# A change to a kernel

A Trainium2 kernel in raw Bass. Each change is traced through the code before it is run; then its result is given, and at the end why.

## The inputs

From the reference program:

~~~python
kernel_name = 'mk_decoder_postln_d1_seqx_r4_8dabd5'
~~~

The reference program's inputs, by name, type and shape:

~~~text
x: float32 [8, 256, 256]
ctx_1024: float32 [8, 120, 256]
mask_BxS2_if0: int32 [8, 120]
L0_attn_Wq: float32 [256, 256]
L0_attn_Wk: float32 [256, 256]
L0_attn_Wv: float32 [256, 256]
L0_attn_Wb: float32 [256, 4]
L0_attn_conv_q_w: float32 [256, 4]
L0_attn_conv_k_w: float32 [256, 4]
L0_attn_conv_v_w: float32 [256, 4]
L0_attn_ms_w3: float32 [256, 3]
L0_attn_ms_w15: float32 [256, 15]
L0_attn_ms_w31: float32 [256, 31]
L0_attn_kernel_mix_w: float32 [192, 64]
L0_attn_channel_mixer_w: float32 [256, 256]
L0_attn_fusion_w1: float32 [268, 512]
L0_attn_fusion_b1: float32 [512]
L0_attn_fusion_w2: float32 [512, 12]
L0_attn_fusion_b2: float32 [12]
L0_attn_o_norm_w: float32 [64]
L0_attn_Wo: float32 [256, 256]
L0_xattn_Wk: float32 [256, 256]
L0_xattn_bk: float32 [256]
L0_xattn_Wv: float32 [256, 256]
L0_xattn_bv: float32 [256]
L0_xattn_Wq: float32 [256, 256]
L0_xattn_bq: float32 [256]
L0_xattn_Woff: float32 [80, 256]
L0_xattn_boff: float32 [80]
L0_xattn_Wo: float32 [256, 256]
L0_xattn_bo: float32 [256]
L0_ffn_w_router: float32 [256, 8]
L0_ffn_w1: float32 [8, 256, 1024]
L0_ffn_b1: float32 [8, 1024]
L0_ffn_w2: float32 [8, 1024, 256]
L0_ffn_b2: float32 [8, 256]
~~~

## The kernel

This version passes the check below. Parts that the changes do not touch are left out, as marked.

~~~python
from contextlib import ExitStack
import concourse.bass as bass
from concourse import mybir
P = 128
B, T, D = 8, 256, 256
NC = T // P
H, HD = 4, 64
S2 = 120
XH, XD, NK = 16, 16, 5
E, TOPK, HID = 8, 2, 1024
CAP = int(1.5 * 4 * 512 * TOPK / E)
NT = CAP // P
# ... lines 13 to 15 left out
(M_DIAG8, M_IN32, M_IN128, M_DIAG8T, M_IN32T, M_IN128T, M_INCL, M_EYE, M_BEFORE, M_ONES) = range(10)
NMASK = 10
ROUND = 1.5 * 2.0 ** 23
# ... lines 19 to 22 left out
TAP_AT = {tap: n for n, tap in enumerate(TAP_ORDER)}
INVERSE = ["gram", "gramT", "P2", "P2T", "P4", "T2T", "T8T", "T8", "W", "WT", "W2", "U", "T32T",
           "T32", "Y", "YT", "Y2", "V", "TT", "aT"]
F_USES = ["k_proj", "v_proj", "q_proj"]
A_USES = (["sums", "k_tok", "v_tok", "k_chan"]
          + [f"{s}{c}" for s in INVERSE for c in range(NC)]
          + ["u0", "wT1", "S0", "o0", "u1", "o1"]
          + ["mix", "ms", "statT", "hid0", "hid1", "logit", "oT", "attn"])
B_USES = (["Kt", "Vt", "x1T", "Qc", "off0", "off1", "Qt"]
          + [f"dist{k}{half}_{j}" for k in range(NK) for half in range(2) for j in range(XH // 4)])
R_USES = ["ctxT", "xout", "x2T", "route", "pos"]
G_USES = [f"gather{k}_{c}" for k in range(NK) for c in range(NC)]
C_USES = ([f"xeT{j}" for j in range(NT // 2)] + [f"h{m}{a}" for m in range(HID // P) for a in "ab"]
# ... lines 36 to 42 stand in the diff
    res=1, x2_out=16, slot_out=16, gate_out=16, scatter=64,
    w_in0=32, w_in1=32, be_in0=32, be_in1=32, xe_in0=16, xe_in1=16, y_out=16,
    f_in0=48, f_in1=48, row_in0=64, row_in1=64, mix=4, fvar=4, frs=1, fo=2, out_done=16,
)
LATE = ["u0", "S0", "u1", "o1", "mix", "ms", "statT", "hid", "logit", "fuse", "gate", "rms", "oT",
        "attn", "norm"]
SEGMENTS = dict(
    A=["sums", "k_tok", "k_chan"] + INVERSE + LATE,
    B=(["tables", "x1T", "Qc", "off", "mod", "Qt", "first0", "first1"]
       + [f"{part}{k}{half}" for k in range(NK) for half in range(2)
# ... lines 53 to 67 stand in the diff
            for at, segment in zip(BESIDE[name], SEGMENTS[name]) if at == n]
def run(**stages):
    ahead = {name: next(stages[name]) for name in stages}
    for name, segment in order(list(stages)):
        if name in stages and ahead[name] == segment:
# ... lines 73 to 77 left out
def total(name, i, k):
    return i * PER[name] + k
def bank_ring(ctx, nc, name, uses, banks):
    return dict(
        use={u: n for n, u in enumerate(uses)}, uses=len(uses), banks=banks,
# ... lines 83 to 89 left out
def was_read(ring, use):
    return ring["read"][place(ring, use)[0]]
def wait_read(ring, eng, i, *uses):
    last = {}
    for b, n in [place(ring, u) for u in uses]:
        last[b] = max(n, last[b]) if b in last else n
    for b in last:
        eng.wait_ge(ring["read"][b], i * ring["per"][b] + last[b] + 1)
# ... lines 98 to 102 left out
def wait_filled(ring, eng, i, use):
    eng.wait_ge(ring["filled"], i * ring["uses"] + ring["use"][use] + 1)
    return bank_of(ring, use)
def wait_filled_before(ring, eng, i):
    at_least(eng, ring["filled"], i * ring["uses"])
def decoder_layer(nc, x_tok, xT, ctxT, mask, wqkv, wb, convw, msw, kmix, cmix, fw1, fw1s, fb1, fw2,
# ... lines 109 to 119 left out
    with ctx:
        phase1 = ExitStack()
        def keep(name, shape, dt=f32):
            return ctx.enter_context(nc.sbuf_tensor(name, shape, dt))
        def sb(name, shape, dt=f32):
            return phase1.enter_context(nc.sbuf_tensor(name, shape, dt))
        sem = {n: ctx.enter_context(nc.semaphore(n)) for n in PER}
# ... lines 127 to 130 left out
        psum = [ctx.enter_context(nc.psum_tensor(f"bank{b}", [P, 512], f32)) for b in range(8)]
        F = bank_ring(ctx, nc, "F", F_USES, psum[3:4])
        A = bank_ring(ctx, nc, "A", A_USES, psum[0:3])
        R = bank_ring(ctx, nc, "R", R_USES, psum[3:4])
        Bk = bank_ring(ctx, nc, "B", B_USES, psum[4:6])
# ... lines 136 to 183 left out
        XT = [[sb(f"XT{s}_{c}", [P, H, P]) for s in range(3)] for c in range(NC)]
        W = [[sb(f"W{s}_{c}", [P, H, P]) for s in range(3)] for c in range(NC)]
        Ta = [sb(f"Ta{c}", [P, H, P]) for c in range(NC)]
        Tb = [sb(f"Tb{c}", [P, H, P]) for c in range(NC)]
        Tn = [sb(f"Tn{c}", [P, H, P]) for c in range(NC)]
# ... lines 189 to 193 left out
        S_sb = sb("S", [P, H, HD])
# ... lines 195 to 221 left out
        Lb = sb("L", [96, 1])
        rL = sb("rL", [96, 1])
        x1T = sb("x1T", [P, 2, T])
        QT = sb("QT", [P, 2, T])
        Qs = sb("Qs", [P, NC, D])
        ixp = sb("ixp", [97, 3, T], bf16)
        tab = sb("tab", [S2, XH, 2, XD])
        nhat = [sb(f"nhat{j}", [S2, XH // 2, T]) for j in range(2)]
        loc = nhat[1][0:96, 0:3, :]
        tmp = nhat[1][0:96, 3:6, :]
        gs = sb("gs", [P, NC, 2 + NK, XH, XD])
        prod = [sb(f"prod{j}", [P, NC, XH, XD]) for j in range(2)]
# ... lines 234 to 237 left out
        av = gs[:, :, 2:, :, :]
# ... lines 239 to 279 left out
        b1_sb = [ctx.enter_context(nc.sbuf_tensor(f"b1_{j}", [P, HID // P], f32)) for j in range(2)]
# ... lines 281 to 292 left out
        def mask4(m):
            return mk[:, m, :].unsqueeze(1).broadcast_to([P, H, P])
# ... lines 295 to 314 left out
        def _(sp):
# ... lines 316 to 320 left out
            def a_loads(i):
                wait_filled_before(A, sp, i)
                sp.dma_start(xTf_sb[:, :, :], xT[i, :, :, :]).then_inc(sem["xTf_in"], 16)
                at_least(sp, sem["x1"], i * PER["x1"])
                sp.dma_start(xt_sb[:, :, :], x_tok[i, :, :, :]).then_inc(sem["xt_in"], 16)
            def b_loads(i):
                if not (isinstance(i, int) and i == 0):
                    wait_filled(Bk, sp, i - 1, "Vt")
                sp.dma_start(ctxT_sb[:, :, :], ctxT[i, :, :, :]).then_inc(sem["ctx_in"], 16)
                at_least(sp, sem["ixp"], i * PER["ixp"])
                sp.dma_start(mask_sb[:, :], mask[i, :].partition_broadcast(96))\
                    .then_inc(sem["mask_in"], 16)
            def stores(i):
                sp.wait_ge(sem["x2"], total("x2", i, 2))
                sp.dma_start(x2_dram[i, :, :, :], x2[:, :, :]).then_inc(sem["x2_out"], 16)
                sp.wait_ge(sem["slots"], total("slots", i, PER["slots"]))
# ... lines 337 to 371 left out
            sp.wait_ge(sem["scatter"], B * PER["scatter"])
            sp.wait_ge(sem["gate_out"], B * PER["gate_out"])
            sp.wait_ge(sem["slot_out"], B * PER["slot_out"])
            sp.wait_ge(sem["x2_out"], B * PER["x2_out"])
# ... lines 376 to 394 left out
            def d_store(i, j):
                sp.wait_ge(sem["fo"], (i + 1) * PER["fo"])
# ... lines 397 to 405 left out
            sp.wait_ge(sem["out_done"], B * PER["out_done"])
        @block.tensor
        def _(pe):
# ... lines 409 to 441 left out
            def per_head(i, use, lhsT, rhs, after=()):
                bank = take(A, pe, i, use, *after)
                for h in range(H):
                    if rhs is None:
                        last = turn(bank[:, h * P:(h + 1) * P], lhsT(h))
                    else:
                        last = mm(bank[:, h * P:(h + 1) * P], lhsT(h), rhs(h))
                last.then_inc(A["filled"], 1)
            def stage_f(i):
# ... lines 451 to 454 left out
                chan_product(F, i, "k_proj", wqkv_sb[:, 1, :, :], xT_sb)
                yield "v"
                chan_product(F, i, "v_proj", wqkv_sb[:, 2, :, :], xT_sb)
                yield "q"
                chan_product(F, i, "q_proj", wqkv_sb[:, 0, :, :], xT_sb)
            def stage_a(i):
# ... lines 461 to 481 left out
                steps = {
                    "gram": lambda c: per_head(i, f"gram{c}", lambda h: kz[:, h // 2, h % 2, chunk(c)],
                                               lambda h: kz[:, h // 2, h % 2, chunk(c)],
                                               ["k_chan"]),
# ... lines 486 to 498 stand in the diff
                                              lambda h: Tb[c][:, h, :], [f"P4{c}", f"T2T{c}"]),
                    "T8": lambda c: per_head(i, f"T8{c}", lambda h: Ta[c][:, h, :], None,
                                             [f"T8T{c}"]),
                    "aT": lambda c: per_head(i, f"aT{c}", lambda h: kz[:, h // 2, h % 2, chunk(c)],
                                             lambda h: qk[:, 0, h // 2, chunk(c)]),
                }
                for s, (t, w, wt, w2_, u, tt) in enumerate(
                        [("T8", "W", "WT", "W2", "U", "T32T"), ("T32", "Y", "YT", "Y2", "V", "TT")]):
# ... lines 507 to 514 stand in the diff
                                                    lambda h: W[c][0][:, h, :],
                                                    [f"{w}{c}", f"{wt}{c}"]),
                            u: lambda c: per_head(i, f"{u}{c}", lambda h: W[c][2][:, h, :],
                                                  lambda h: Ta[c][:, h, :], [f"{w2_}{c}"]),
                            tt: lambda c: per_head(i, f"{tt}{c}", lambda h: W[c][0][:, h, :],
# ... lines 520 to 522 left out
                steps["T32"] = lambda c: per_head(i, f"T32{c}", lambda h: Ta[c][:, h, :], None,
                                                  [f"T32T{c}"])
                for name in INVERSE:
# ... lines 526 to 531 left out
                for h in range(H):
                    last = mm(bank[:, h * HD:(h + 1) * HD], Ta[0][:, h, :],
# ... lines 534 to 537 left out
                for h in range(H):
                    last = mm(bank[(h % 2) * HD:(h % 2 + 1) * HD, (h // 2) * P:(h // 2 + 1) * P],
                              kb[:, h * HD:(h + 1) * HD], Ta[1][:, h, :])
# ... lines 541 to 569 left out
                pe.wait_ge(sem["taps"], total("taps", i, PER["taps"]))
# ... lines 571 to 580 left out
                pe.wait_ge(sem["stat"], total("stat", i, 3))
# ... lines 582 to 605 left out
                pe.wait_ge(sem["on"], total("on", i, 1))
# ... lines 607 to 609 left out
            def stage_b(i):
                yield "tables"
                pe.wait_ge(sem["ctx_in"], total("ctx_in", i, 16))
                for use, t in (("Kt", 0), ("Vt", 1)):
# ... lines 614 to 617 left out
                    last.then_inc(Bk["filled"], 1)
                yield "x1T"
                pe.wait_ge(sem["x1"], total("x1", i, 2))
                turn_tiles(Bk, i, "x1T", x1)
# ... lines 622 to 624 left out
                for n, groups in ((0, (0, 1)), (1, (2,))):
# ... lines 626 to 630 left out
                    last.then_inc(Bk["filled"], 1)
                yield "Qt"
                turn_chans(Bk, i, "Qt", QT)
                def distances(k, half, part):
                    for j in (2 * part, 2 * part + 1):
# ... lines 636 to 640 left out
                        last.then_inc(Bk["filled"], 1)
                def gathers(k, half, c):
# ... lines 643 to 651 left out
                    elif c == NC - 1:
                        last.then_inc(sem["hats_used"], 1)
                yield "first0"
                pe.wait_ge(sem["ixp"], total("ixp", i, PER["ixp"]))
# ... lines 656 to 660 left out
                for k in range(NK):
                    for half in range(2):
                        yield f"gather{k}{half}"
                        pe.wait_ge(sem["nhat"], total("nhat", i, 2 * k + half + 1))
                        if k == 0 and half == 0:
                            wait_read(Bk, pe, i, "Kt", "Vt")
# ... lines 667 to 674 left out
            def stage_r(i):
                yield "ctxT"
                pe.wait_ge(sem["actx"], total("actx", i, 2))
                if not (isinstance(i, int) and i + 2 >= B):
                    wait_read(F, pe, i + 2, "q_proj")
# ... lines 680 to 697 left out
            def stage_c(e, pair, j):
                pe.wait_ge(sem[f"w_in{j}"], (pair + 1) * PER["w_in0"])
                pe.wait_ge(sem[f"xe_in{j}"], (pair + 1) * PER["xe_in0"])
# ... lines 701 to 725 left out
            run(F=stage_f(0))
            run(A=stage_a(0), F=stage_f(1))
            run(A=stage_a(1), B=stage_b(0), F=stage_f(2))
            run(A=stage_a(2), B=stage_b(1), R=stage_r(0), F=stage_f(3))
            with pe.Fori(2, B - 2) as i:
                run(A=stage_a(i + 1), B=stage_b(i), R=stage_r(i - 1), F=stage_f(i + 2))
# ... lines 732 to 734 left out
            for ring in (F, R, A, Bk, G):
# ... lines 736 to 743 left out
        def _(act):
            def read_out(ring, i, use, dst, view, func=ACT.Copy, **kw):
                bank = wait_filled(ring, act, i, use)
                nc.scalar.activation(dst, view(bank), func, **kw).then_inc(was_read(ring, use), 1)
# ... lines 748 to 751 left out
            def per_head(bank):
                return bank[:, :].rearrange("p (h t) -> p h t", h=H)
            def samples(c, k):
                step = 2 + k - k % 2
                return gs[:, c, k % 2:3 + k:step, :, :]
            def keys_values(bank):
                return bank[:, :].rearrange("p (h a d) -> p a h d", a=2, h=XH)
            def stage_f(i):
# ... lines 760 to 765 stand in the diff
                yield "sums"
                wait_read(A, act, i, "sums")
                act.activation(bth[:, :, :], sums[:, 16:24].rearrange("p (c h) -> p c h", c=NC),
                               ACT.Tanh, scale=0.5).then_inc(sem["beta_th"], 1)
                yield "k_tok"
                read_out(A, i, "v_tok", vt[:, :, :], halves)
                yield "k_chan"
                bank = wait_filled(A, act, i, "k_chan")
                for m in range(2):
# ... lines 775 to 781 stand in the diff
                for name in INVERSE:
                    yield name
                    for c in range(NC):
                        if name in into:
                            read_out(A, i, f"{name}{c}", into[name](c)[:, :, :], per_head)
                yield "u0"
                read_out(A, i, "u0", u_sb[0][:, :], lambda b: b[:, 0:D])
                read_out(A, i, "wT1", wTn[:, :, :],
                         lambda b: b[:, 0:2 * P].rearrange("p (c t) -> p c t", c=2), scale=-1.0)
# ... lines 791 to 797 left out
                last.then_inc(was_read(A, "S0"), 1)
# ... lines 799 to 805 left out
                read_out(A, i, "statT", gst[:, :], lambda b: b[0:3 * H, 0:T], scale=1.0 / HD)
                yield "hid"
                for n in range(2):
                    bank = wait_filled(A, act, i, f"hid{n}")
                    for m in range(2):
                        last = nc.scalar.activation(hdn[n][:, m, :], bank[:, m * T:(m + 1) * T],
                                                    ACT.Gelu, bias=fb1_sb[:, 2 * n + m:2 * n + m + 1])
                    last.then_inc(was_read(A, f"hid{n}"), 1)
                yield "logit"
                act.wait_ge(sem["fuse"], total("fuse", i, 2))
                act.activation(lex[:, :, :], lg[:, :, :], ACT.Exp).then_inc(sem["wexp"], 1)
                yield "oT"
                read_out(A, i, "oT", oT[:, :, :], halves)
            def stage_b(i):
                yield "x1T"
                read_out(Bk, i, "x1T", x1T[:, :, :], halves)
                yield "Qc"
                bank = wait_filled(Bk, act, i, "Qc")
                for m in range(2):
                    last = nc.scalar.activation(QT[:, m, :], bank[:, m * T:(m + 1) * T],
                                                ACT.Identity, bias=bq_sb[:, m:m + 1])
                last.then_inc(was_read(Bk, "Qc"), 1)
                yield "Qt"
                at_least(act, sem["prod"], total("prod", i, 0))
                read_out(Bk, i, "Qt", Qs[:, :, :], halves, scale=0.5 * XD ** -0.5)
                def distances(k, half, part):
# ... lines 832 to 844 stand in the diff
                            yield f"gather{k}1"
                            if k == 0:
                                at_least(act, sem["actx"], total("actx", i, 0))
                            if k > 1:
                                act.wait_ge(sem["prod"], total("prod", i, k - 1))
                            if k + 1 < NK:
                                read_out(G, i, f"gather{k}_0", samples(0, k), keys_values)
                        if k + 1 < NK:
                            yield f"dist{k}{half}"
                            if half:
                                act.wait_ge(G["filled"], i * G["uses"] + (k + 1) * NC)
                            else:
                                act.wait_ge(sem["hats_used"], total("hats_used", i, k + 1))
                            distances(k + 1, half, 0)
                            if half:
# ... lines 860 to 865 stand in the diff
                yield "exp"
                act.wait_ge(sem["scs"], total("scs", i, 2))
                act.activation(sce[:, :, :, :], scd[:, :, :, :], ACT.Exp).then_inc(sem["sexp"], 1)
                yield "ctxT"
# ... lines 870 to 875 left out
            def stage_c(e, pair, j):
                act.wait_ge(sem[f"be_in{j}"], (pair + 1) * PER["be_in0"])
                for n in range(NT // 2):
                    read_out(C, e, f"xeT{n}", xeT[:, :, 2 * n * P:(2 * n + 2) * P], halves)
                for m in range(HID // P):
                    for part, (lo, hi) in (("a", (0, 512)), ("b", (512, CAP))):
                        read_out(C, e, f"h{m}{part}", hT[:, m, lo:hi],
                                 lambda b, n=hi - lo: b[:, 0:n], ACT.Relu,
                                 bias=b1_sb[j][:, m:m + 1])
# ... lines 885 to 887 left out
            run(F=stage_f(0))
            run(A=stage_a(0), F=stage_f(1))
            run(A=stage_a(1), B=stage_b(0), F=stage_f(2))
            run(A=stage_a(2), B=stage_b(1), R=stage_r(0), F=stage_f(3))
            with act.Fori(2, B - 2) as i:
                run(A=stage_a(i + 1), B=stage_b(i), R=stage_r(i - 1), F=stage_f(i + 2))
# ... lines 894 to 902 left out
        def _(dve):
            given, batch = {}, {}
            def begin(i, names):
                for name in names:
                    given[name], batch[name] = 0, i
            def end(names):
                for name in names:
                    assert given[name] == PER[name], (name, given[name], PER[name])
            def count_in(ins, name):
                given[name] += 1
                ins.then_inc(sem[name], 1)
            def own(name, k):
                dve.wait_ge(sem[name], batch[name] * PER[name] + k)
            def link(ins, name):
                count_in(ins, name)
                own(name, given[name])
            def stage_f(i):
                names = ("conv", "silu")
                begin(i, names)
                def short_conv(t):
                    for tap in range(4):
                        for hf in range(2):
                            w = convw_sb[:, t, hf, tap:tap + 1]
                            src = pre[:, t, hf, tap:tap + T]
                            if tap == 0:
                                ins = dve.tensor_scalar(y[:, t, hf, :], src, w, None, ALU.mult)
                            else:
                                own("conv", given["conv"] - 1)
                                ins = dve.scalar_tensor_tensor(y[:, t, hf, :], src, w,
                                                               y[:, t, hf, :], ALU.mult, ALU.add)
                            count_in(ins, "conv")
                def silu(n, t, dst):
                    dve.wait_ge(sem["tanh"], total("tanh", i, n))
# ... lines 936 to 944 stand in the diff
                        wait_filled(A, dve, i - 1, "o1")
                    silu(n + 1, t, vpad[:, :, PAD:] if name == "v" else qk[:, t, :, :])
                end(names)
            def taps(i):
                begin(i, ("taps",))
                for n in range(len(TAPS_AT)):
                    yield n
                    for tap, scale, hf in TAP_ORDER[given["taps"]:given["taps"] + TAPS_AT[n]]:
                        w = msw_sb[scale][:, hf, tap:tap + 1]
                        at = PAD - (TAPS[scale] - 1) + tap
                        src = vpad[:, hf, at:at + T]
                        dst = acc[:, scale, hf, :]
                        if tap == 0:
                            ins = dve.tensor_scalar(dst, src, w, None, ALU.mult)
                        else:
                            own("taps", TAP_AT[tap - 1, scale, hf] + 1)
                            ins = dve.scalar_tensor_tensor(dst, src, w, dst, ALU.mult, ALU.add)
                        count_in(ins, "taps")
                end(("taps",))
            def stage_a(i):
                names = ("beta", "t1", "stat", "fuse", "osum", "orms", "on", "var1", "x1")
# ... lines 966 to 968 left out
                dve.tensor_copy(sums[:, :], bank[:, 0:24]).then_inc(was_read(A, "sums"), 1)
                dve.wait_ge(sem["beta_th"], total("beta_th", i, 1))
                count_in(dve.tensor_scalar(beta[:, :, :], bth[:, :, :], 0.5, 0.5, ALU.mult, ALU.add),
# ... lines 972 to 977 left out
                dve.tensor_tensor(split(kn[:, :, :]),
                                  bank[:, :].rearrange("p (c h d) -> p c h d", c=NC, h=H),
                                  heads(rinv[:, :, 1, :]), ALU.mult)\
                    .then_inc(was_read(A, "k_tok"), 1)
                def evict(use, dst, in1, op):
                    bank = wait_filled(A, dve, i, use)
                    dve.tensor_tensor(dst, bank[:, :].rearrange("p (h t) -> p h t", h=H), in1, op)\
                        .then_inc(was_read(A, use), 1)
                for name in INVERSE:
                    yield name
                    for c in range(NC):
                        use = f"{name}{c}"
                        if name == "gram":
# ... lines 991 to 1005 stand in the diff
                        elif name in ("T8T", "T32T", "TT"):
                            evict(use, Ta[c][:, :, :], Tb[c][:, :, :], ALU.add)
                            wait_read(A, dve, i, use)
                        elif name == "aT":
                            evict(use, aT[c][:, :, :], mask4(M_INCL), ALU.mult)
                for c in range(NC):
                    yield ("S0", "o1")[c]
                    bank = wait_filled(A, dve, i, f"o{c}")
                    dve.tensor_tensor(delta[:, c, :].rearrange("p (h d) -> p h d", h=H),
                                      bank[:, 0:D].rearrange("p (h d) -> p h d", h=H),
                                      rinv[:, c, 0, :].unsqueeze(2).broadcast_to([P, H, HD]),
                                      ALU.mult).then_inc(was_read(A, f"o{c}"), 1)
                yield "ms"
                wait_read(A, dve, i, "o0", "o1", "v_tok", "ms")
                for n, src in enumerate((ms, delta, vt)):
                    count_in(dve.tensor_reduce(st[:, :, n * H:(n + 1) * H], split(src[:, :, :]),
                                             AX.X, ALU.add, apply_absolute_value=True), "stat")
                yield "logit"
                bank = wait_filled(A, dve, i, "logit")
                dve.tensor_tensor(lg[:, :, :].rearrange("p (c h) x -> p c (h x)", c=NC),
                                  bank[:, 0:6 * H].rearrange("p (c x) -> p c x", c=NC),
                                  fb2_sb[:, :].unsqueeze(1).broadcast_to([P, NC, 3 * H]),
                                  ALU.add).then_inc(was_read(A, "logit"), 1)
                wait_read(A, dve, i, "logit")
                link(dve.tensor_reduce(lmx[:, :], lg[:, :, :], AX.X, ALU.max), "fuse")
                def over3(ap):
                    return ap.unsqueeze(2).broadcast_to([P, NC * H, 3])
                link(dve.tensor_tensor(lg[:, :, :], lg[:, :, :], over3(lmx[:, :]), ALU.subtract),
                     "fuse")
                yield "fuse"
                dve.wait_ge(sem["wexp"], total("wexp", i, 1))
                link(dve.tensor_reduce(lmx[:, :], lex[:, :, :], AX.X, ALU.add), "fuse")
                link(dve.reciprocal(lmx[:, :], lmx[:, :]), "fuse")
                link(dve.tensor_tensor(wts[:, :, :], lex[:, :, :], over3(lmx[:, :]), ALU.mult),
                     "fuse")
# ... lines 1041 to 1045 left out
                link(dve.tensor_tensor(o1[:, :, :], o1[:, :, :], o2[:, :, :], ALU.add), "osum")
                yield "gate"
                dve.wait_ge(sem["v3"], total("v3", i, 1))
                link(dve.tensor_tensor(o1[:, :, :], o1[:, :, :], o3[:, :, :], ALU.add), "osum")
                yield "rms"
                dve.wait_ge(sem["osq"], total("osq", i, 1))
                link(dve.tensor_reduce(rms[:, :].rearrange("p (c h) -> p c h", c=NC),
                                       split(o2[:, :, :]), AX.X, ALU.add), "orms")
                link(dve.tensor_scalar(rms[:, :], rms[:, :], 1.0 / HD, EPS, ALU.mult, ALU.add),
                     "orms")
                yield "oT"
                dve.wait_ge(sem["orr"], total("orr", i, 1))
                link(dve.tensor_tensor(split(o1[:, :, :]), split(o1[:, :, :]),
                                       heads(rrms[:, :].rearrange("p (c h) -> p c h", c=NC)),
                                       ALU.mult), "on")
# ... lines 1061 to 1063 left out
                dve.tensor_tensor(xr[:, :, :], bank[:, :].rearrange("p (c d) -> p c d", c=NC),
                                  xt_sb[:, :, :], ALU.add).then_inc(was_read(A, "attn"), 1)
# ... lines 1066 to 1071 left out
            def moments(src, bn, m, v, var):
                for c in range(NC):
                    count_in(dve.bn_stats(bn[:, c, :], src[:, c, :]), var)
                own(var, given[var])
                dve.nop(nofuse=True)
                for c in range(NC):
                    last = dve.bn_aggr(m[:, c, :], bn[:, c, :])
                link(last, var)
                link(dve.tensor_scalar(v[:, :], m[:, :, 1], EPS, None, ALU.add), var)
            def normalize(i, src, dst, m, r, rs, done):
                dve.wait_ge(sem[rs], total(rs, i, 1))
                for c in range(NC):
# ... lines 1084 to 1090 stand in the diff
                link(dve.tensor_copy(maskf[:, :], mask_sb[:, :]), "length")
                link(dve.tensor_reduce(msum[:, :], maskf[:, :], AX.X, ALU.add), "length")
                link(dve.tensor_scalar(Lb[:, :], msum[:, :], -1.0, float(S2 - 1), ALU.mult, ALU.add),
                     "length")
                link(dve.reciprocal(rL[:, :], Lb[:, :]), "length")
                for n, use in enumerate(("Kt", "Vt")):
# ... lines 1097 to 1105 stand in the diff
                for n, groups in ((0, (0, 1)), (1, (2,))):
                    bank = wait_filled(Bk, dve, i, f"off{n}")
                    for m, g in enumerate(groups):
                        last = dve.scalar_tensor_tensor(loc[:, g, :], bank[0:96, m * T:(m + 1) * T],
# ... lines 1110 to 1152 stand in the diff
                score(i, NK - 1)
                end(names)
            def stage_r(i):
                names = ("scs", "att", "av0", "actx", "var2", "x2", "rmax", "top", "ohs", "count",
                         "slots")
                begin(i, names)
                yield "max"
                dve.wait_ge(sem["scr"], total("scr", i, NK))
                link(dve.tensor_reduce(scm[:, :, :], sc[:, :, :, :].rearrange("p c k h -> p c h k"),
                                       AX.X, ALU.max), "scs")
                def over_k(ap):
                    return ap.unsqueeze(2).broadcast_to([P, NC, NK, XH])
                link(dve.tensor_tensor(scd[:, :, :, :], sc[:, :, :, :], over_k(scm[:, :, :]),
                                       ALU.subtract), "scs")
                yield "exp"
                dve.wait_ge(sem["sexp"], total("sexp", i, 1))
                link(dve.tensor_reduce(scm[:, :, :], sce[:, :, :, :].rearrange("p c k h -> p c h k"),
                                       AX.X, ALU.add), "att")
                link(dve.reciprocal(scm[:, :, :], scm[:, :, :]), "att")
                link(dve.tensor_tensor(sce[:, :, :, :], sce[:, :, :, :], over_k(scm[:, :, :]),
                                       ALU.mult), "att")
                link(dve.tensor_tensor(av[:, 0, :, :, :], gs[:, 0, 2:, :, :],
                                       sce[:, 0, :, :].unsqueeze(3)
                                       .broadcast_to([P, NK, XH, XD]), ALU.mult), "av0")
                yield "ctx"
                for c in range(NC):
                    if c == 1:
                        dve.wait_ge(sem["av"], total("av", i, 1))
                    count_in(dve.tensor_reduce(actx[:, c, :].rearrange("p (h d) -> p h d", h=XH),
                                             av[:, c, :, :, :].rearrange("p k h d -> p h d k"),
# ... lines 1183 to 1186 left out
                dve.tensor_tensor(xr2[:, :, :], bank[:, :].rearrange("p (c d) -> p c d", c=NC),
                                  res[:, :, :], ALU.add).then_inc(was_read(R, "xout"), 1)
# ... lines 1189 to 1192 left out
                at_least(dve, sem["scatter"], total("scatter", i, 0))
# ... lines 1194 to 1200 left out
                dve.tensor_tensor(prd[:, :, :], logits, over_e(prm[:, :]), ALU.subtract)\
                    .then_inc(was_read(R, "route"), 1)
# ... lines 1203 to 1229 left out
                dve.tensor_copy(pos[:, :, :], bank[:, 0:NC * E].rearrange("p (c e) -> p c e", c=NC))\
                    .then_inc(was_read(R, "pos"), 1)
# ... lines 1232 to 1256 left out
            def score(i, k):
                dve.wait_ge(sem["prod"], total("prod", i, k + 1))
                count_in(dve.tensor_reduce(sc[:, :, k, :], prod[k % 2][:, :, :, :], AX.X, ALU.add),
                       "scr")
            def stage_c(e, pair, j):
                dve.wait_ge(sem[f"be_in{j}"], (pair + 1) * PER["be_in0"])
                at_least(dve, sem["y_out"], pair * 2 * PER["y_out"])
                for n in range(NT // 2):
                    bank = wait_filled(C, dve, e, f"y{n}")
                    dve.tensor_tensor(ye[j][:, 2 * n:2 * n + 2, :],
                                      bank[:, :].rearrange("p (t d) -> p t d", t=2),
                                      b2_sb[j][:, :].unsqueeze(1).broadcast_to([P, 2, D]),
                                      ALU.add).then_inc(was_read(C, f"y{n}"), 1)
            def stage_d(i, pair, j):
                names = ("mix", "fvar", "fo")
                begin(i, names)
                dve.wait_ge(sem[f"f_in{j}"], total("f_in0", pair, PER["f_in0"]))
                dve.wait_ge(sem[f"row_in{j}"], total("row_in0", pair, PER["row_in0"]))
# ... lines 1275 to 1284 left out
                at_least(dve, sem["out_done"], pair * 2 * PER["out_done"])
# ... lines 1286 to 1299 left out
            run(F=stage_f(0))
            run(A=stage_a(0), F=stage_f(1), T=taps(0))
            run(A=stage_a(1), B=stage_b(0), F=stage_f(2), T=taps(1))
            run(A=stage_a(2), B=stage_b(1), R=stage_r(0), F=stage_f(3), T=taps(2))
            with dve.Fori(2, B - 2) as i:
                run(A=stage_a(i + 1), B=stage_b(i), R=stage_r(i - 1), F=stage_f(i + 2),
                    T=taps(i + 1))
            run(A=stage_a(B - 1), B=stage_b(B - 2), R=stage_r(B - 3), T=taps(B - 1))
# ... lines 1308 to 1320 left out
        def _(pool):
            def rsqrt(dst, src, shape, name):
                n = 1
                for d in shape:
                    n *= d
                h = half_m[:, 0:n]
                if len(shape) == 2:
                    h = h.rearrange("p (a b) -> p a b", a=shape[0])
# ... lines 1329 to 1335 stand in the diff
            def stage_a(i):
                yield "sums"
                wait_read(A, pool, i, "sums")
                pool.nop(nofuse=True)
                pool.tensor_scalar(sums[:, 0:16], sums[:, 0:16], 1e-6, None, ALU.add)\
# ... lines 1341 to 1352 left out
                                   beta[:, 1, :].unsqueeze(2).broadcast_to([P, H, HD]),
                                   ALU.mult).then_inc(sem["kb"], 1)
                yield "gram"
                for c in range(NC):
# ... lines 1357 to 1362 stand in the diff
                                   heads(wts[:, :, 2].rearrange("p (c h) -> p c h", c=NC)),
                                   ALU.mult).then_inc(sem["v3"], 1)
                yield "gate"
                pool.wait_ge(sem["osum"], total("osum", i, 2))
                pool.tensor_tensor(o2[:, :, :], o1[:, :, :], o1[:, :, :], ALU.mult)\
                    .then_inc(sem["osq"], 1)
                yield "rms"
                pool.wait_ge(sem["orms"], total("orms", i, 2))
                rsqrt(rrms[:, :], rms[:, :], [8], "orr")
                yield "attn"
# ... lines 1373 to 1378 stand in the diff
                        pool.wait_ge(sem["x1"], total("x1", i, 2))
                        if not (isinstance(i, int) and i == 0):
                            wait_read(R, pool, i - 1, "xout")
                        pool.tensor_tensor(res[:, :, :], x1[:, :, :],
                                           xb_sb[:, 2, :].unsqueeze(1).broadcast_to([P, NC, D]),
                                           ALU.add).then_inc(sem["res"], 1)
                    yield f"hats{k}1" if k + 1 < NK else f"gather{k}1"
                    if k == 0:
                        wait_read(Bk, pool, i, "Qt")
                    for c in range(NC):
                        wait_read(G, pool, i, f"gather{k}_{c}")
                    at_least(pool, sem["scr"], total("scr", i, max(0, k - 1)))
                    pool.tensor_tensor(prod[k % 2][:, :, :, :], gs[:, :, k % 2, :, :],
                                       split(Qs[:, :, :], XH), ALU.mult).then_inc(sem["prod"], 1)
            def stage_r(i):
                yield "exp"
                pool.wait_ge(sem["att"], total("att", i, 3))
                pool.tensor_tensor(av[:, 1, :, :, :], gs[:, 1, 2:, :, :],
                                   sce[:, 1, :, :].unsqueeze(3).broadcast_to([P, NK, XH, XD]),
                                   ALU.mult).then_inc(sem["av"], 1)
# ... lines 1399 to 1402 left out
                pool.wait_ge(sem["slots"], total("slots", i, PER["slots"]))
                pool.nop(nofuse=True)
# ... lines 1405 to 1411 left out
                            oob_is_err=False).then_inc(sem["scatter"], 16)
            def stage_d(pair, j):
                pool.wait_ge(sem[f"f_in{j}"], total("f_in0", pair, PER["f_in0"]))
# ... lines 1415 to 1445 left out
            pool.wait_ge(sem["y_out"], E * PER["y_out"])
            stage_d(0, 0)
            with pool.Fori(0, B // 2 - 1) as pair:
# ... lines 1449 to 1451 left out
                pool.wait_ge(sem["fo"], total("fo", i, PER["fo"]))
                stage_d(pair + 1, 0)
                norm_d(i + 1, 1)
                pool.wait_ge(sem["fo"], total("fo", i + 1, PER["fo"]))
# ... lines 1456 to 1476 left out
        head, at = divmod(row, 3 * HD)
# ... lines 1478 to 1485 left out
        for part in range(3):
# ... lines 1487 to 1533 left out
~~~

## The check

Each version is built for the chip and then run in the instruction-level simulator with its race detector on. The run must end, and the outputs must be finite and agree with the reference within bounds. A version can fail by a data race, a semaphore race, a deadlock, NaN or inf, wrong values, a read of memory that it has not written, or a refusal by the build. The simulator fills memory that was never written with NaN and refuses most reads of bytes that still belong to an earlier tile.

## Change 1, to the kernel above

~~~diff
--- before.py
+++ after.py
@@ -36,7 +36,7 @@
           + [f"y{j}" for j in range(NT // 2)])
 PER = dict(
     xT_in=16, xTf_in=16, xt_in=16, conv=24, tanh=3, silu=3, sq=2, rinv=2, beta_th=1, beta=2, vb=1, kb=1,
-    x8=2, t1=2, taps=98, stat=3, fuse=6, wexp=1, v3=1, osum=2, osq=1, orms=2, orr=1, on=1,
+    x8=2, t1=4, xm=4, taps=98, stat=3, fuse=6, wexp=1, v3=1, osum=2, osq=1, orms=2, orr=1, on=1,
     var1=4, rstd1=1, x1=2,
     ctx_in=16, mask_in=16, length=4, ixp=13, nhat=10, hats_used=5, prod=5, scr=5, scs=2, sexp=1, att=3, av=1,
     av0=1, actx=2, var2=4, rstd2=1, x2=2, rmax=1, rexp=1, top=11, ohs=2, count=2, slots=12,
@@ -53,15 +53,14 @@
           for part in ("gather", "dist", "hats") if part == "gather" or k + 1 < NK]
        + ["last"]),
     R=["max", "exp", "ctx", "ctxT", "xout", "norm", "x2T", "route", "top", "pos", "slots"],
-    F=["k", "v", "q"],
+    F=[name + part for name in "kvq" for part in ("", "_conv", "_act")],
 )
 TAPS_AT = [3] * 3 + [5] * 19
 SEGMENTS["T"] = list(range(len(TAPS_AT)))
 LAST = len(SEGMENTS["A"])
 BESIDE = dict(
-    A=range(LAST), B=[n * LAST // len(SEGMENTS["B"]) for n in range(len(SEGMENTS["B"]))],
-    R=[0, 1, 2, 4, 6, 8, 10, 12, 14, 16, 18],
-    F=[3 + len(INVERSE) + n for n in (1, 5, 8)], T=range(len(TAPS_AT)),
+    A=range(LAST), B=[0, 1, 2, 3, 3, 4, 7, 8] + list(range(9, LAST)),
+    R=[0, 1, 2, 4, 6, 8, 10, 12, 14, 16, 18], F=range(22, 31), T=range(len(TAPS_AT)),
 )
 def order(names):
     return [(name, segment) for n in range(LAST) for name in "ABRFT" if name in names
@@ -486,13 +485,14 @@
                     "gramT": lambda c: per_head(i, f"gramT{c}", lambda h: nbG[c][:, h, :], None,
                                                 [f"gram{c}"]),
                     "P2": lambda c: (pe.wait_ge(sem["x8"], total("x8", i, c + 1)),
+                                     pe.wait_ge(sem["t1"], total("t1", i, 2 * c + 1)),
                                      per_head(i, f"P2{c}", lambda h: XT[c][0][:, h, :],
                                               lambda h: X8[c][:, h, :], [f"gramT{c}"])),
                     "P2T": lambda c: per_head(i, f"P2T{c}", lambda h: X8[c][:, h, :],
                                               lambda h: XT[c][0][:, h, :]),
                     "P4": lambda c: per_head(i, f"P4{c}", lambda h: W[c][1][:, h, :],
                                              lambda h: W[c][0][:, h, :], [f"P2{c}", f"P2T{c}"]),
-                    "T2T": lambda c: (pe.wait_ge(sem["t1"], total("t1", i, c + 1)),
+                    "T2T": lambda c: (pe.wait_ge(sem["t1"], total("t1", i, 2 * c + 2)),
                                       per_head(i, f"T2T{c}", lambda h: W[c][0][:, h, :],
                                                lambda h: Ta[c][:, h, :])),
                     "T8T": lambda c: per_head(i, f"T8T{c}", lambda h: W[c][2][:, h, :],
@@ -507,8 +507,9 @@
                     def level(s=s, t=t, w=w, wt=wt, w2_=w2_, u=u, tt=tt):
                         xo = s + 1
                         return {
-                            w: lambda c: per_head(i, f"{w}{c}", lambda h: XT[c][xo][:, h, :],
-                                                  lambda h: Tn[c][:, h, :], [f"{t}{c}"]),
+                            w: lambda c: (pe.wait_ge(sem["xm"], total("xm", i, 2 * c + xo)),
+                                          per_head(i, f"{w}{c}", lambda h: XT[c][xo][:, h, :],
+                                                  lambda h: Tn[c][:, h, :], [f"{t}{c}"])),
                             wt: lambda c: per_head(i, f"{wt}{c}", lambda h: Tn[c][:, h, :],
                                                    lambda h: XT[c][xo][:, h, :]),
                             w2_: lambda c: per_head(i, f"{w2_}{c}", lambda h: W[c][1][:, h, :],
@@ -760,6 +761,7 @@
                 for n, (name, t) in enumerate((("k", 1), ("v", 2), ("q", 0))):
                     yield name
                     read_out(F, i, f"{name}_proj", pre[:, t, :, 3:], halves)
+                    yield name + "_act"
                     act.wait_ge(sem["conv"], total("conv", i, 8 * (n + 1)))
                     act.activation(th[:, t, :, :], y[:, t, :, :], ACT.Tanh).then_inc(sem["tanh"], 1)
             def stage_a(i):
@@ -775,7 +777,7 @@
                     rows = slice(m * HD, (m + 1) * HD)
                     last = act.activation(kz[rows, :, m, :], halves(bank)[rows], ACT.Copy)
                 last.then_inc(was_read(A, "k_chan"), 1)
-                into = {"P2": lambda c: W[c][0], "P2T": lambda c: W[c][1], "P4": lambda c: W[c][2],
+                into = {"gramT": lambda c: XT[c][2], "P2": lambda c: W[c][0], "P2T": lambda c: W[c][1], "P4": lambda c: W[c][2],
                         "T8": lambda c: Tn[c], "W": lambda c: W[c][0], "WT": lambda c: W[c][1],
                         "W2": lambda c: W[c][2], "T32": lambda c: Tn[c], "Y": lambda c: W[c][0],
                         "YT": lambda c: W[c][1], "Y2": lambda c: W[c][2]}
@@ -832,13 +834,19 @@
                     for j in (2 * part, 2 * part + 1):
                         read_out(Bk, i, f"dist{k}{half}_{j}", nhat[half][:, 2 * j:2 * j + 2, :],
                                  lambda b: b[0:S2, :].rearrange("p (m t) -> p m t", m=2), ACT.Abs)
+                def weights(k, half):
+                    wait_read(Bk, act, i, f"dist{k}{half}_2", f"dist{k}{half}_3")
+                    act.activation(nhat[half][:, :, :], nhat[half][:, :, :], ACT.Relu, scale=-1.0,
+                                   bias=1.0).then_inc(sem["nhat"], 1)
                 yield "first0"
                 at_least(act, G["filled"], i * G["uses"])
                 distances(0, 0, 0)
                 distances(0, 0, 1)
+                weights(0, 0)
                 yield "first1"
                 distances(0, 1, 0)
                 distances(0, 1, 1)
+                weights(0, 1)
                 for k in range(NK):
                     for half in range(2):
                         if half:
@@ -860,6 +868,7 @@
                                 read_out(G, i, f"gather{k}_1", samples(1, k), keys_values)
                             yield f"hats{k}{half}"
                             distances(k + 1, half, 1)
+                            weights(k + 1, half)
                 for c in range(NC):
                     read_out(G, i, f"gather{NK - 1}_{c}", samples(c, NK - 1), keys_values)
             def stage_r(i):
@@ -936,9 +945,10 @@
                     count_in(dve.scalar_tensor_tensor(dst, th[:, t, :, :], 1.0, y[:, t, :, :],
                                                     ALU.add, ALU.mult), "silu")
                 for n, (name, t) in enumerate((("k", 1), ("v", 2), ("q", 0))):
-                    yield name
+                    yield name + "_conv"
                     wait_read(F, dve, i, f"{name}_proj")
                     short_conv(t)
+                    yield name + "_act"
                     if name == "v" and not (isinstance(i, int) and i == 0):
                         dve.wait_ge(sem["taps"], i * PER["taps"])
                     if name == "q" and not (isinstance(i, int) and i == 0):
@@ -991,15 +1001,11 @@
                             evict(use, nbG[c][:, :, :],
                                   nbeta[:, c, :].unsqueeze(2).broadcast_to([P, H, P]), ALU.mult)
                         elif name == "gramT":
-                            bank = wait_filled(A, dve, i, use)
-                            for n, m in enumerate((M_IN128T, M_IN32T, M_DIAG8T)):
-                                last = dve.tensor_tensor(
-                                    XT[c][2 - n][:, :, :],
-                                    bank[:, :].rearrange("p (h t) -> p h t", h=H), mask4(m), ALU.mult)
-                            last.then_inc(was_read(A, use), 1)
                             wait_read(A, dve, i, use)
-                            link(dve.tensor_tensor(Ta[c][:, :, :], XT[c][0][:, :, :], mask4(M_EYE),
-                                                   ALU.add), "t1")
+                            link(dve.tensor_tensor(XT[c][0][:, :, :], XT[c][2][:, :, :],
+                                                   mask4(M_DIAG8T), ALU.mult), "t1")
+                            link(dve.tensor_tensor(Ta[c][:, :, :], XT[c][0][:, :, :],
+                                                   mask4(M_EYE), ALU.add), "t1")
                         elif name in ("T2T", "U", "V"):
                             evict(use, Tb[c][:, :, :], Ta[c][:, :, :], ALU.add)
                             wait_read(A, dve, i, use)
@@ -1084,7 +1090,7 @@
                     count_in(dve.tensor_scalar(dst[:, c, :], src[:, c, :], m[:, c, 0:1],
                                              r[:, c:c + 1], ALU.subtract, ALU.mult), done)
             def stage_b(i):
-                names = ("length", "ixp", "nhat", "scr")
+                names = ("length", "scr")
                 begin(i, names)
                 yield "tables"
                 dve.wait_ge(sem["mask_in"], total("mask_in", i, 16))
@@ -1097,9 +1103,9 @@
                     bank = wait_filled(Bk, dve, i, use)
                     dve.scalar_tensor_tensor(tab[:, :, n, :],
                                              bank[0:S2, 0:D].rearrange("p (h d) -> p h d", h=XH),
-                                             (-1.0, -0.5)[n],
+                                             (1.0, 0.5)[n],
                                              xb_sb[0:S2, n, :].rearrange("p (h d) -> p h d", h=XH),
-                                             ALU.mult, ALU.subtract)\
+                                             ALU.mult, ALU.add)\
                         .then_inc(was_read(Bk, use), 1)
                 at_least(dve, G["filled"], i * G["uses"])
                 yield "off"
@@ -1110,43 +1116,10 @@
                                                         offc_sb[:, g:g + 1], posq[:, :],
                                                         ALU.add, ALU.add)
                     last.then_inc(was_read(Bk, f"off{n}"), 1)
-                wait_read(Bk, dve, i, "off0", "off1")
-                yield "mod"
-                link(dve.tensor_scalar(tmp[:, :, :], loc[:, :, :], rL[:, :], None, ALU.mult), "ixp")
-                link(dve.tensor_scalar(tmp[:, :, :], tmp[:, :, :], ROUND, None, ALU.add), "ixp")
-                link(dve.tensor_scalar(tmp[:, :, :], tmp[:, :, :], ROUND, Lb[:, :], ALU.subtract,
-                                       ALU.mult), "ixp")
-                link(dve.tensor_tensor(loc[:, :, :], loc[:, :, :], tmp[:, :, :], ALU.subtract),
-                     "ixp")
-                link(dve.tensor_scalar(tmp[:, :, :], loc[:, :, :], Lb[:, :], 0.0, ALU.mult,
-                                       ALU.is_lt), "ixp")
-                link(dve.tensor_scalar(tmp[:, :, :], tmp[:, :, :], Lb[:, :], None, ALU.mult), "ixp")
-                link(dve.tensor_tensor(loc[:, :, :], loc[:, :, :], tmp[:, :, :], ALU.add), "ixp")
-                link(dve.tensor_scalar(loc[:, :, :], loc[:, :, :], S2 / (S2 - 1.0), -0.5, ALU.mult,
-                                       ALU.add), "ixp")
-                wait_filled_before(Bk, dve, i)
-                link(dve.tensor_copy(ixp[0:96, :, :], loc[:, :, :]), "ixp")
-                link(dve.tensor_tensor(loc[:, :, :], loc[:, :, :], ixp[0:96, :, :], ALU.subtract),
-                     "ixp")
-                count_in(dve.tensor_copy(ixp[32:64, :, :], loc[32:64, :, :]), "ixp")
-                link(dve.tensor_copy(ixp[64:96, :, :], loc[64:96, :, :]), "ixp")
-                link(dve.tensor_tensor(ixp[64:96, :, :], loc[64:96, :, :], ixp[64:96, :, :],
-                                       ALU.subtract), "ixp")
-                def weights(k, half):
-                    wait_read(Bk, dve, i, f"dist{k}{half}_{XH // 4 - 1}", f"dist{k}{half}_{XH // 4 - 2}")
-                    count_in(dve.tensor_scalar(nhat[half][:, :, :], nhat[half][:, :, :], 1.0, 0.0,
-                                               ALU.subtract, ALU.min), "nhat")
-                yield "first0"
-                weights(0, 0)
-                yield "first1"
-                weights(0, 1)
                 for k in range(NK - 1):
                     if k:
                         yield f"gather{k}0"
                         score(i, k - 1)
-                    for half in range(2):
-                        yield f"hats{k}{half}"
-                        weights(k + 1, half)
                 yield f"gather{NK - 1}0"
                 score(i, NK - 2)
                 yield "last"
@@ -1329,7 +1302,7 @@
                 pool.tensor_tensor(dst, src, h, ALU.pow).then_inc(sem[name], 1)
             def stage_f(i):
                 for n, name, t in ((1, "k", 1), (3, "q", 0)):
-                    yield name
+                    yield name + "_act"
                     pool.wait_ge(sem["silu"], total("silu", i, n))
                     pool.tensor_tensor(sq[:, t, :, :], qk[:, t, :, :], qk[:, t, :, :], ALU.mult)\
                         .then_inc(sem["sq"], 1)
@@ -1357,6 +1330,14 @@
                     wait_read(A, pool, i, f"gram{c}")
                     pool.tensor_tensor(X8[c][:, :, :], nbG[c][:, :, :], mask4(M_DIAG8), ALU.mult)\
                         .then_inc(sem["x8"], 1)
+                yield "gramT"
+                for c in range(NC):
+                    pool.wait_ge(sem["t1"], total("t1", i, 2 * c + 1))
+                    pool.tensor_tensor(XT[c][1][:, :, :], XT[c][2][:, :, :], mask4(M_IN32T),
+                                       ALU.mult).then_inc(sem["xm"], 1)
+                    pool.wait_ge(sem["xm"], total("xm", i, 2 * c + 1))
+                    pool.tensor_tensor(XT[c][2][:, :, :], XT[c][2][:, :, :], mask4(M_IN128T),
+                                       ALU.mult).then_inc(sem["xm"], 1)
                 yield "fuse"
                 pool.wait_ge(sem["fuse"], total("fuse", i, 5))
                 pool.tensor_tensor(split(o3[:, :, :]), split(vt[:, :, :]),
@@ -1373,6 +1354,37 @@
                 pool.wait_ge(sem["var1"], total("var1", i, 4))
                 rsqrt(rstd[:, :], ve[:, :], [2], "rstd1")
             def stage_b(i):
+                given = [0]
+                def link(ins, name):
+                    given[0] += 1
+                    ins.then_inc(sem[name], 1)
+                    pool.wait_ge(sem[name], total(name, i, given[0]))
+                    pool.nop(nofuse=True)
+                yield "mod"
+                wait_read(Bk, pool, i, "off0", "off1")
+                pool.wait_ge(sem["length"], total("length", i, PER["length"]))
+                pool.nop(nofuse=True)
+                link(pool.tensor_scalar(tmp[:, :, :], loc[:, :, :], rL[:, :], None, ALU.mult), "ixp")
+                link(pool.tensor_scalar(tmp[:, :, :], tmp[:, :, :], ROUND, None, ALU.add), "ixp")
+                link(pool.tensor_scalar(tmp[:, :, :], tmp[:, :, :], ROUND, Lb[:, :], ALU.subtract,
+                                       ALU.mult), "ixp")
+                link(pool.tensor_tensor(loc[:, :, :], loc[:, :, :], tmp[:, :, :], ALU.subtract),
+                     "ixp")
+                link(pool.tensor_scalar(tmp[:, :, :], loc[:, :, :], Lb[:, :], 0.0, ALU.mult,
+                                       ALU.is_lt), "ixp")
+                link(pool.tensor_scalar(tmp[:, :, :], tmp[:, :, :], Lb[:, :], None, ALU.mult), "ixp")
+                link(pool.tensor_tensor(loc[:, :, :], loc[:, :, :], tmp[:, :, :], ALU.add), "ixp")
+                link(pool.tensor_scalar(loc[:, :, :], loc[:, :, :], S2 / (S2 - 1.0), -0.5, ALU.mult,
+                                       ALU.add), "ixp")
+                wait_filled_before(Bk, pool, i)
+                pool.nop(nofuse=True)
+                link(pool.tensor_copy(ixp[0:96, :, :], loc[:, :, :]), "ixp")
+                link(pool.tensor_tensor(loc[:, :, :], loc[:, :, :], ixp[0:96, :, :], ALU.subtract),
+                     "ixp")
+                link(pool.tensor_copy(ixp[32:64, :, :], loc[32:64, :, :]), "ixp")
+                link(pool.tensor_copy(ixp[64:96, :, :], loc[64:96, :, :]), "ixp")
+                link(pool.tensor_tensor(ixp[64:96, :, :], loc[64:96, :, :], ixp[64:96, :, :],
+                                       ALU.subtract), "ixp")
                 for k in range(NK):
                     if k == 3:
                         yield "gather30"
~~~

### Trace

1. Hunks in order.
- `PER`: `t1` 2 to 4, new `xm=4`.
- `SEGMENTS["F"]` grows to nine names; `BESIDE` for B and F is rewritten.
- PE: `P2` gains a `t1` wait, `T2T` waits `2c+2`, `W`/`Y` wait `xm` at `2c+xo`.
- ACT: new `_act` yield; `gramT` is copied from its A bank into `XT[c][2]`; new `weights` (Relu in place on `nhat[half]`, increments `nhat`).
- DVE: new F yields; `gramT` makes `XT[c][0]` and `Ta[c]` from SBUF; `tab` changes sign; the `mod` chain and `weights` leave.
- Pool: `_act` yield; `gramT` masks into `XT[c][1]` and `XT[c][2]`; the `mod` chain on `loc`, `tmp`, `ixp`.

2. Segment counts. `LAST` = 3+20+15 = 38. B has 8 + 10 gathers + 8 dist + 8 hats + 1 = 35 names. The new list has 8 + 29 = 37 positions, and `zip` stops at 35. Positions: tables 0, x1T 1, Qc 2, off 3, mod 3, Qt 4, first0 7, first1 8, gather00 9, up to last 35. On A, gram is 3, gramT 4, P2 5, aT 22, o1 26, ms 28. F runs k 22, k_conv 23, k_act 24, v 25 to v_act 27, q 28 to q_act 30. Every yield in the new code follows its list order, so each generator advances.

3. `t1` and `xm`. DVE links twice per chunk: values 1, 2 for c=0 and 3, 4 for c=1, total 4. `P2` waits 1 and 3 (`XT[c][0]` written), `T2T` waits 2 and 4 (`Ta[c]` written). Pool waits `t1` 1 and 3. It then writes `XT[c][1]` (`xm` 1, 3), waits on that value, and overwrites `XT[c][2]` (`xm` 2, 4). Could the overwrite pass DVE's read of `XT[c][2]`? `t1` at `2c+1` is the completion of that read. `W` (xo=1) waits 1 and 3, `Y` (xo=2) waits 2 and 4. For i=7 all values gain 28. These match.

4. ACT's write of `XT[c][2]`. It follows `wait_filled` on `gramT{c}` of batch i. PE issued `Y`/`YT` of batch i-1 earlier, and the Trainium skill (PSUM — Partial Sum Buffer) states that matmuls start and complete in program order. The earlier DVE and Pool accesses precede `Y` of batch i-1 through `xm`. The bank now has one reader, ACT, and `was_read` gets one increment as before. DVE's `wait_read(A, dve, i, use)` orders its first read after the copy.

5. Signs. Before, the weight was min(|d|-1, 0) against `tab` = -(bank) - `xb`. Now it is relu(1-|d|) against bank + `xb`. Both factors flip, so the product is unchanged, with 0.5 for V in both versions.

6. ACT `weights`. It waits on its own reads `dist.._2` and `dist.._3`, the last use of each of the two Bk banks (`XH // 4` = 4). Since `wait_read` counts per bank, `_0` and `_1` are covered too. Increments are 2 + 8 = 10 = `PER["nhat"]`, in order 2k+half+1.

7. `loc` and `tmp` alias `nhat[1]`. DVE writes `loc` after `at_least(dve, G["filled"], i * G["uses"])`. Pool begins after `wait_read(Bk, pool, i, "off0", "off1")`, so it inherits that order for `tmp`. ACT overwrites `nhat[1]` at `first1` after `wait_filled` on `dist01_j`, which PE issues after `pe.wait_ge(sem["ixp"], total("ixp", i, 13))`. Pool links 8 + 5 = 13, equal to `PER["ixp"]`. `ixp` is rewritten after `wait_filled_before(Bk, pool, i)`. This closes.

8. `rL`, `Lb`, `msum`, `maskf`. Pool reads `rL` and `Lb` after `length` reaches 4(i+1). Who stops DVE rewriting them for batch i+1? DVE first waits `mask_in` at 16(i+2). SP issues that load after `at_least(sp, sem["ixp"], (i+1) * 13)`, the end of Pool's chain for batch i. That line orders the rewrite.

9. Waits lost by DVE: `wait_read` on off, `wait_filled_before(Bk)`, the dist reads. Does `tab` of batch i depend on them? It is written after `wait_filled` on `Kt`/`Vt` of batch i, which PE issues after the gathers of batch i-1. `score` keeps its own `prod` wait.

10. Deadlock in the loop body. Pool at slot 3 runs A gram, then B mod. That needs off0/off1 read by DVE at slot 3, after gram, which needs only PE. Pool gramT at slot 4 needs DVE gramT at 4, ACT gramT at 4 and PE gramT at 4; none waits on a later Pool step. PE `first0` at 7 needs `ixp` from slot 3. For F: `taps` of the batch finish at slot 21, before v_act at 27; `o1` fills at 26, before q_act at 30. Bank 3 is shared with R; `xout` to `pos` end at slot 16, and k_proj starts at 22 (before: 24). No cycle shows.

11. Moved F timing. ACT writes `pre[:, t]` after the previous batch's conv, which it waited for through `conv`. k silu writes `qk[:, 1]` at slot 24, and Pool writes `sq` then. PE's earlier reads sit at `sums` and `k_tok`. The waits of `chan_product` and the `xT` load are left out. The k step still sits after `aT` on every engine (PE 22 after A aT, DVE 24), with the same chain from PE through ACT to DVE.

12. Legality of new operands. No Pool operand is in PSUM; the Trainium skill (GPSIMD Engine Reference) bars that, and `loc`, `tmp`, `ixp`, `XT`, `mk` are SBUF. Partition starts are 0, 32 and 64, equal on input and output. Pool newly runs `tensor_scalar` with pointer scalars `rL`, `Lb` on 96 partitions, the pair mult/`is_lt`, subtract/mult, and `tensor_tensor` with mixed fp32 and bf16 operands. Which ALU operations and dtype mixes Pool accepts, the Trainium skill does not say. ACT newly takes `bias=1.0` as a constant with Relu; the Trainium skill (ScalarE: Activation LUTs) allows immediate scale and bias. No printed line shows a refusal, and no line excludes one.

13. Pool neighbours. Each link waits on its own completion and adds `pool.nop`. In gramT the read of `XT[c][2]` and its overwrite are split by the `xm` wait. The following c=1 pair touches other tensors. After `mod`, the `prod` step touches `gs` and `Qs`, guarded by its unchanged waits. No new memory is allocated; one semaphore is added.

14. Weighing. All new counts agree with `PER`, and every new cross-engine access traced has an ordering line. The riskiest new access is Pool's in-place `XT[c][2]` mask, closed by `pool.wait_ge(sem["t1"], total("t1", i, 2 * c + 1))` and the `xm` wait; next is the `rL`/`Lb` rewrite, closed by SP's `ixp` wait. The open risk is a build refusal of the Pool arithmetic in step 12, which would come before any run but which the printed lines do not establish. The forecast is a pass, with that reservation.

Verdict before the run: it passes the check (chance of passing: 57 in 100).

### Result

The version failed with a data race.

~~~text
RaceCondition: Serialization hazard (Pool instruction with Q7 core 2 reading SBUF partitions 32-47 then Pool instruction with Q7 core 0 reading SBUF partitions 32-47): the earlier instruction completes at semaphore $155 >= 64 and engine Pool has only waited for $155 >= 0 when the current instruction issues; two Q7 cores both reading, or both writing, the same 16 SBUF partitions at the same time can corrupt data and hang the Pool engine (seen on trn2 hardware). Make the Pool engine wait for the earlier instruction's completion before it issues the current one.
Earlier instruction:
I-10220 :  PL DMACopy out=[dt.float32@expert_in_set:[[256, 6144], [1, 256]]] in=[dt.float32@x2_set+256:[[512, 128], [1, 256]], dt.uint32@sslot_i_set+3:[[4, 128], [1, 1]], R[Pool_val_6143_10218]] queue=qPoolDynamic mode=Copy oob_is_err=False cce_op=AluOpType.bypass single_packet=False ant_dge_precooked=False  update:S[scatter]+=16
Current instruction:
I-10369 :  PL TensorCopy out=[dt.bfloat16@ixp_set+24576:[[768, 32], [1, 768]]] in=[dt.float32@nhat1_set+65536:[[2048, 32], [1, 768]]]  update:S[ixp]++1
~~~

## Trying a fix

The message pairs a scatter with `pool.tensor_copy(ixp[32:64, :, :], loc[32:64, :, :])`. The scatter reads `sslot_i` on 128 partitions from 0, so partitions 32-47 belong to core 2. The copy starts at partition 32, so core 0 reads them. Semaphore $155 is `scatter`: the named DMA completes at 64, `PER["scatter"]`, while Pool's last wait is 0. It is likely the fourth scatter of batch 0, issued at `slots` before the `mod` of batch 2. The `ixp` links wait only for compute. The change set this off by moving the shifted copies to Pool; step 12 checked legality, not core ownership. When `stage_b(i)` reaches `mod`, batches 0 to i-2 have scattered. Pool must wait for (i-1) * 64. One wait before the first copy also covers both instructions on 64:96.

~~~diff
--- before.py
+++ after.py
@@ -1378,4 +1378,6 @@
                                        ALU.add), "ixp")
                 wait_filled_before(Bk, pool, i)
+                if not (isinstance(i, int) and i < 2):
+                    pool.wait_ge(sem["scatter"], total("scatter", i - 1, 0))
                 pool.nop(nofuse=True)
                 link(pool.tensor_copy(ixp[0:96, :, :], loc[:, :, :]), "ixp")
~~~

The wait asks for 64 at batch 2 and 64 more at each later batch, exactly the scatters issued before `mod`. Those of batch i-1 follow at `slots`, after the wait in Pool's order, so no uncounted increment races and no cycle arises. Batches 0 and 1 need no wait. The existing `nop` follows it. A count off by a batch would deadlock; the main risk is a second fault in the loop or tail that this one hid. Chance of passing: 82 in 100.

The patched version passed the check.

The run confirms that one `scatter` wait is enough for the check; it was not run on a chip. The patch cures the fault and keeps the whole chain on Pool. It gives up overlap of older scatters with the copy and subtraction on 0:96, which need no such wait. The batch count rests on Pool's left-out `run` lines. "A count off by a batch would deadlock" holds only when too high; too low leaves the hazard.

## Why change 1 failed

The rule comes from the message: two Q7 cores must not both read, or both write, the same 16 SBUF partitions at once. Cores count from the operand's start partition, and the hazard goes by partitions, so different tensors give no protection; Pool has to wait for the earlier instruction's completion, here the DMA's.

The earlier operations of the chain start at partition 0 and keep core 2 on 32-47. In the first kernel this copy ran on DVE, with no Q7 core involved. The hazard is real on trn2: the message names corrupt data and a hung Pool engine.

The trace in hindsight. Step 12 wrote "Partition starts are 0, 32 and 64, equal on input and output" and closed the matter as legality. The sentence is true, but the step never asked which Q7 core serves each partition when an operand starts at 32.

Step 13, "Pool neighbours", looked only at `link`, `gramT` and `prod`. It never visited Pool's `stage_r`, whose printed `.then_inc(sem["scatter"], 16)` shows DMAs on the same engine. No printed Pool line between `slots` and the next `mod` waits on `scatter`. Positions 18 and 3 put the two in consecutive `run` calls, if Pool's left-out calls match those of the other engines.

Step 14 therefore ranked the wrong access riskiest. The counts of steps 2, 3, 6 and 7 hold on recount. Step 10 is off by one, without effect on its conclusion: the 98 taps finish at slot 20, not 21, since 3 * 3 + 5 * 18 = 99 already covers them. The refusal feared in step 12 did not come: the failing version built, and the patched version passes with all 13 `ixp` operations on Pool.

To carry over. When an instruction moves to Pool, compare the start partitions of its operands with those of the Pool instructions before and after it that can be in flight beside it, DMAs of the previous loop trip included. Where two different Q7 cores would both read, or both write, the same 16 partitions, check that Pool waits for the earlier instruction's completion before it issues the later one, even where the tensors differ.
